# Minimum-cost sequence alignment, grouped-query attention, then a top-two mixture of experts

A Trainium2 kernel in raw Bass, and a series of changes to it. Each change is traced through the code, then its result is given.

The kernel aligns two sequences per batch by a cost recurrence, adds the aligned rows into X, and runs normalisation, grouped-query attention and a router over 8 batches of 256 rows. Attention is software-pipelined over 16 heads per batch: the tensor engine makes scores, the vector engine's `maxima` writes `Sm`, the scalar engine's `exps` reads it, and transposed probabilities feed the products in `PO`. The work around the heads (`prep` and `post` steps) is placed at fixed head numbers and passes through two PSUM slots `M`, counted by `s_mp` and `s_mf`. Router rows are scattered into per-expert lists in DRAM; each engine then loops over 256-row tiles of eight experts, loading `XS`, a view of `Sm`, and adding the weighted results into `out`. Every order between engines comes from explicit semaphores.

## The inputs

The reference program's inputs, by name, type and shape:

~~~text
x: float32 [8, 256, 256]
ctx_1024: float32 [8, 120, 256]
L0_ffn_norm1_w: float32 [256]
L0_ffn_Wq: float32 [256, 256]
L0_ffn_Wk: float32 [256, 64]
L0_ffn_Wv: float32 [256, 64]
L0_ffn_Wo: float32 [256, 256]
L0_ffn_norm2_w: float32 [256]
L0_ffn_router_w: float32 [256, 8]
L0_ffn_router_b: float32 [8]
L0_ffn_W1: float32 [8, 256, 1024]
L0_ffn_b1: float32 [8, 1024]
L0_ffn_W2: float32 [8, 256, 1024]
L0_ffn_b2: float32 [8, 1024]
L0_ffn_W3: float32 [8, 1024, 256]
L0_ffn_b3: float32 [8, 256]
~~~

## The kernel

This version passes the check below. Parts that the changes do not touch are left out, as marked.

~~~python
import concourse.bass as bass
from concourse import mybir
from contextlib import ExitStack
B, S, D = 8, 256, 256
T1 = 120
P = 128
NT = B * S // P
CW, NC = 32, 8
LANES = 16
SLOTS = T1 + NC
SB = 16
PADR = NC - 1
RROWS = PADR + SLOTS
BIG = 1e30
NH, NG, DK = 16, 4, 16
HPG = NH // NG
NE, F = 8, 1024
FC = F // P
GT = 256
CAP = B * S + GT
META = 4
RW = D + META
def xattn_moe_kernel(nc, A, out):
    fp32 = mybir.dt.float32
    f32r = mybir.dt.float32r
    u8 = mybir.dt.uint8
    i32 = mybir.dt.int32
    ALU = mybir.AluOpType
    ACT = mybir.ActivationFunctionType
    AX = mybir.AxisListType.X
    ctx = ExitStack()
    with ctx:
        def sb(name, shape, dt=fp32):
            return ctx.enter_context(nc.sbuf_tensor(name, shape, dt))
        def pb(name, shape, dt=fp32):
            return ctx.enter_context(nc.psum_tensor(name, shape, dt))
        def sem(name):
            return ctx.enter_context(nc.semaphore(name))
        kind = "Internal"
        dsk = nc.dram_tensor("dist_skewed", [SLOTS, P, CW], fp32, kind=kind).ap()
        rcost = nc.dram_tensor("cum_cost", [B, RROWS, S], fp32, kind=kind).ap()
        fptr = nc.dram_tensor("back_ptr", [B, T1, S], u8, kind=kind).ap()
        xs_rows = nc.dram_tensor("expert_rows", [NE * CAP, RW], fp32, kind=kind).ap()
        arena = sb("arena", [P, 30912])
        at = [0]
        def carve(rows, *shape, dt=fp32):
            n = 1
            for x in shape:
                n *= x
            if dt == u8:
                n //= 4
            v = arena[0:rows, at[0]:at[0] + n]
            at[0] += n
            if dt != fp32:
                v = v.bitcast(dt)
            if len(shape) == 3:
                return v.rearrange("p (a b c) -> p a b c", a=shape[0], b=shape[1])
            if len(shape) == 2:
                return v.rearrange("p (a b) -> p a b", a=shape[0])
            return v
        DS = carve(P, SLOTS, CW)
        SS = carve(P, SLOTS + 1, CW + 1)
        RA = carve(T1, B, S + 1)
        RB = carve(T1, B, S + 1)
        bigt = arena[:, at[0]:at[0] + 1024]
        FT = carve(B, T1, S, dt=u8)
        C = carve(T1, B, D)
        FV = carve(T1, B, S)
        HV = carve(T1, B, S)
# ... lines 70 to 74 left out
        LN = carve(P, 2, 2, D)
        lnT = carve(P, 2, 2 * S)
        sqT = carve(P, 2, 2 * S)
        cT2 = carve(P, 2, 2 * T1)
        dd = carve(T1, B, S)
        csq = carve(T1, D)
        Pm = DS[0:T1, 0:B * S // CW, :].rearrange("p t k -> p (t k)").rearrange("p (b j) -> p b j", b=B)
        at[0] = 0
        W1 = [carve(P, 2, F) for _ in range(2)]
        W2 = [carve(P, 2, F) for _ in range(2)]
        W3 = [carve(P, FC, D) for _ in range(2)]
        b3b = carve(P, NE, D)
        NR = 4
        Sm = carve(P, NR, 3 * P)
        Pe = carve(P, NR, 3 * P)
        PTs = carve(P, NR, 3 * P)
        Z = carve(P, 3, 2, D)
        XN = carve(P, 2, D)
        XR = carve(P, 2, D)
        V = carve(P, 2, 2, NG * DK)
        Oa = carve(P, 2, D)
        OaT = carve(P, 2, S)
        hT = carve(P, 2, S)
        ROW = carve(P, 2, 2, RW)
        X = sb("X", [P, NT, D])
        ident = sb("ident", [P, P])
        identr = sb("identr", [P, P], f32r)
        ones = sb("ones", [P, P])
        tri = sb("tri", [P, P])
# ... lines 104 to 116 left out
        E = sb("E", [B, T1])
        junk = sb("junk", [P, S])
        EI = sb("EI", [T1, B])
        HI = sb("HI", [T1, B])
        Pt = sb("Pt", [T1, 2, S])
        wqkv = sb("wqkv", [P, 2, D + 2 * NG * DK])
        wo = sb("wo", [P, 2, D])
        wr = sb("wr", [P, 2, NE])
# ... lines 125 to 131 left out
        QS = sb("QS", [P, 2, NH, 4, DK], f32r)
        KS = sb("KS", [P, 2, NG, 2, 4, DK], f32r)
        QT = sb("QT", [P, 2, NH // 2, S], f32r)
        KT = sb("KT", [P, 2, NG, S], f32r)
# ... lines 136 to 165 left out
        XS = Sm[:, :, :].rearrange("p a b -> p (a b)")[:, 0:2 * RW].rearrange("p (u w) -> p u w", u=2)
# ... lines 167 to 172 left out
        MT = sb("MT", [P, 2, META])
# ... lines 174 to 177 left out
        M = bank[0:2]
        SC = bank[2:4]
        XB, HB, YB = bank[0], bank[1:4], bank[4:6]
        PTp = bank[4:6]
        PO = bank[6:8]
# ... lines 183 to 213 left out
        def flat(t):
            return t[:, :, :].rearrange("p b j -> p (b j)")
# ... lines 216 to 247 left out
        s_padrow = sem("s_padrow")
        s_pad = sem("s_pad")
        s_regs = sem("s_regs")
        s_we = [sem("s_we0"), sem("s_we1")]
        s_bT = sem("s_bT")
        s_bTs = sem("s_bTs")
        s_xs = sem("s_xs")
        s_xsp = sem("s_xsp")
        s_xsT = sem("s_xsT")
        s_mt = sem("s_mt")
        s_hp = sem("s_hp")
        s_silu = sem("s_silu")
        s_hb = sem("s_hb")
        s_it = sem("s_it")
        s_yf = sem("s_yf")
        s_y = sem("s_y")
        s_wr = sem("s_wr")
        s_add = sem("s_add")
        s_added = sem("s_added")
        PREP = ["xt", "qkv0", "qkv1", "qt0", "qt1", "kt0", "qt2", "qt3", "kt1"]
        POST = ["ot", "y", "ht", "lg", "rk"]
        AT_PREP = {1: "xt", 3: "qkv0", 4: "qkv1", 6: "qt0", 8: "qt1", 9: "kt0", 11: "qt2", 13: "qt3", 14: "kt1"}
        AT_POST = {5: "ot", 7: "y", 10: "ht", 12: "lg", 15: "rk"}
        LATE_PREP = {4: "qkv0", 5: "qkv1"}
        LATE_POST = {9: "hn", 14: "weights"}
# ... lines 273 to 281 left out
        def read_out(engine, name, b):
            k = number[name, b]
            engine.wait_ge(s_mf[k % 2], k // 2 + 1)
        SHIFT = -4.0 * 1e9
        block = ctx.enter_context(nc.Block())
        NSB = SLOTS // SB
        @block.sync
        def _(sp):
# ... lines 290 to 293 left out
            for u in range(2):
                for t, w in ((cos, "cos"), (sin, "sin")):
                    sp.dma_start(t[:, u, :], A[w][u * P:(u + 1) * P, :]).then_inc(s_w, 16)
            for t, w, o, n in ((wqkv, "Wq", 0, D), (wqkv, "Wk", D, NG * DK), (wqkv, "Wv", D + NG * DK, NG * DK),
                               (wo, "Wo", 0, D), (wr, "router_w", 0, NE)):
                sp.dma_start(t[:, :, o:o + n], A[w].rearrange("(c p) n -> p c n", p=P)).then_inc(s_w, 16)
# ... lines 300 to 340 left out
                n = sp.value_load(regs[0:1, e:e + 1], min_val=0, max_val=B * S)
                sp.dma_start(xs_rows[bass.ds(n + e * CAP, GT), :].rearrange("(u p) w -> p u w", p=P),
                             padrow[:, :, :]).then_inc(s_pad, 16)
            sp.wait_ge(s_pad, 16 * NE)
            for q in range(2):
                sp.wait_ge(s_sct[q], 64 * B // 2)
            for e in range(NE):
                with sp.Fori(cum[e], cum[e + 1]) as i:
                    sp.wait_ge(s_xsT, i + 1)
                    sp.wait_ge(s_mt, i + 1)
                    row = nc.s_assert_within((i - cum[e]) * GT + e * CAP, e * CAP, e * CAP + B * S,
                                             skip_runtime_bounds_check_because="a list has B * S rows at most")
                    sp.dma_start(XS, xs_rows[bass.ds(row, GT), :].rearrange("(u p) w -> p u w", p=P)).then_inc(s_xs, 16)
        @block.gpsimd
        def _(pool):
            pool.memset(bigt[:, :], BIG).then_inc(s_cst, 1)
            pool.memset(ident[:, :], 0.0).then_inc(s_pool, 1)
            pool.memset(ones[:, :], 1.0)
            pool.memset(eps5[:, :], 1e-5)
# ... lines 360 to 363 left out
            pool.wait_ge(s_pool, 1)
            pool.affine_select(out=ident[:, :], in_=ident[:, :], compare_op=ALU.not_equal, fill=1.0,
                               base=0, pattern=[[-1, P]], channel_multiplier=1).then_inc(s_cst, 1)
            pool.memset(SS[:, 0, :], BIG).then_inc(s_pool, 1)
# ... lines 368 to 390 left out
            def link(ins):
                g[0] += 1
                ins.then_inc(s_g, 1)
                pool.wait_ge(s_g, g[0])
# ... lines 395 to 409 left out
            for b in range(B + 1):
                if b + 1 < B:
                    rope(b + 1)
                if b >= 1:
# ... lines 414 to 417 left out
                    for u in range(2):
                        for k in range(2):
                            pool.indirect_dma_start(xs_rows, bass.IndirectOffsetOnAxis(pos[:, q, u, k:k + 1], 0),
                                                    ROW[:, q, u, :], None).then_inc(s_sct[q], 16)
            pool.wait_ge(s_bout, 16 * (B + 1))
            pool.wait_ge(s_regs, 1)
            tiles = pool.value_load(regs[0:1, 2 * NE - 1:2 * NE], min_val=NE, max_val=8 * NE)
            with pool.Fori(0, tiles) as i:
                pool.wait_ge(s_y, i + 1)
                pool.sem_inc(s_padrow, 1)
                for u in range(2):
                    pool.indirect_dma_start(out, bass.IndirectOffsetOnAxis(ids[:, u:u + 1], 0),
                                            Yb[:, u, :], None, compute_op=ALU.add).then_inc(s_add, 16)
                pool.wait_ge(s_add, 32 * i + 32)
                pool.sem_inc(s_added, 1)
        @block.scalar
        def _(act):
# ... lines 435 to 457 left out
            def link(ins):
                n[0] += 1
                ins.then_inc(s_a, 1)
                act.wait_ge(s_a, n[0])
# ... lines 462 to 467 left out
            def weights(e):
                q = e % 2
                for t, w in ((W1, "W1"), (W2, "W2"), (W3, "W3")):
                    act.dma_start(t[q], A[w][e].rearrange("(c p) n -> p c n", p=P)).then_inc(s_we[q], 16)
# ... lines 472 to 475 left out
            def filled(name, b):
                k = number[name, b]
                act.wait_ge(s_mp, k + 1)
                return M[k % 2], s_mf[k % 2]
            def prep(name, b):
                q = b % 2
                if name == "xt":
                    m, free = filled(name, b)
                    if b:
                        act.wait_ge(s_mp, number["qkv1", b - 1] + 1)
                    act.activation(xrT[:, :, :], m[:, :, :], ACT.Copy).then_inc(free, 1)
                elif name in ("qkv0", "qkv1"):
                    u = int(name[3])
# ... lines 489 to 498 left out
                    act.activation(KS[:, u, :, 0, 0:2, :],
                                   pq[:, D:D + NG * DK].rearrange("p (h d) -> p h d", h=NG).unsqueeze(2).to_broadcast([P, NG, 2, DK]),
                                   ACT.Copy).then_inc(s_qv, 1)
                elif name in ("qt1", "qt3"):
                    m, free = filled(name, b)
# ... lines 504 to 506 left out
                    act.activation(QT[:, q, NH // 4:NH // 2, u * P:(u + 1) * P],
                                   flat(m).rearrange("p (a s) -> p a s", a=4), ACT.Copy).then_inc(free, 1)
            def post(name, b):
                q, z = b % 2, b % 3
                if name == "ot":
                    m, free = filled(name, b)
                    act.activation(OaT[:, :, :], m[:, :, :], ACT.Copy).then_inc(free, 1)
                elif name == "r3":
                    read_out(act, "y", b)
                    for u in range(2):
                        link(act.activation(ajunk[:, :], Z[:, z, u, :], ACT.Square, accum_out=ssq[:, u:u + 1]))
                    link(act.activation(lnq[:, :], ssq[:, :], ACT.Ln, bias=eps6[:, :], scale=1.0 / D))
                    act.activation(r3[:, :], lnq[:, :], ACT.Exp, scale=-0.5).then_inc(s_r3, 1)
                elif name == "ht":
                    m, free = filled(name, b)
                    act.activation(hT[:, :, :], m[:, :, :], ACT.Copy).then_inc(free, 1)
                elif name == "lg":
                    act.wait_ge(s_lg, b + 1)
                    act.activation(ed[:, :], ed[:, :], ACT.Exp).then_inc(s_ed, 1)
            def exps(g):
                q, h = (g // NH) % 2, g % NH
                act.wait_ge(s_mx, g + 1)
                if g >= NR:
                    act.wait_ge(s_ptp, g - NR + 1)
                r = g % NR
                act.activation(Pe[:, r, 0:P], Sm[:, r, 0:P], ACT.Exp, bias=nm[:, q, h, 0:1], scale=-1.0,
                               accum_out=rsum[:, q, h, 0:1])
                act.activation(Pe[:, r, P:3 * P], Sm[:, r, P:3 * P], ACT.Exp, bias=nm[:, q, h, 1:2], scale=-1.0,
                               accum_out=rsum[:, q, h, 1:2]).then_inc(s_exp, 1)
            def evac(g):
                act.wait_ge(s_ptp, g + 1)
                if g >= NR:
                    act.wait_ge(s_pv, g - NR + 1)
                act.activation(PTs[:, g % NR, :], flat(PTp[g % 2])[:, 0:3 * P], ACT.Copy).then_inc(s_pte[g % 2], 1)
            for name in PREP:
                prep(name, 0)
# ... lines 543 to 548 left out
                        post("r3", b - 1)
                    if g < B * NH:
                        exps(g)
                    if h in AT_PREP and b + 1 < B:
                        prep(AT_PREP[h], b + 1)
                    if h in AT_POST and b >= 1:
                        post(AT_POST[h], b - 1)
            act.wait_ge(s_bTs, 1)
            act.wait_ge(s_regs, 1)
            act.sem_inc(s_xsT, 1)
            cum = [0] + [act.value_load(regs[0:1, NE + e:NE + e + 1], min_val=e + 1, max_val=8 * (e + 1)) for e in range(NE)]
            for e in range(NE):
                if 1 <= e < NE - 1:
                    act.wait_ge(s_it, cum[e])
                    weights(e + 1)
                with act.Fori(cum[e], cum[e + 1]) as i:
                    act.wait_ge(s_xsp, i + 1)
                    act.activation(xsT[:, :, :], XB[:, :, :], ACT.Copy).then_inc(s_xsT, 1)
                    for f in range(FC):
                        act.wait_ge(s_hp, i * FC + f + 1)
                        act.wait_ge(s_hb, i * FC + f + 2)
                        act.activation(silu[:, f % 2, :], HB[f % 3][:, 0, :], ACT.Silu,
                                       bias=b1T[:, e, f:f + 1]).then_inc(s_silu, 1)
        @block.tensor
        def _(pe):
            pe.wait_ge(s_cst, 2)
            def dist(b):
                q = b % 2
                pe.wait_ge(s_lnT, b + 1)
                pe.wait_ge(s_cT, b + 1)
                if b >= 2:
                    pe.wait_ge(s_d2, b - 1)
                o = pD[q][0:T1, 0, :]
                for c in range(2):
                    pe.matmul(o, cT2[:, q, c * T1:(c + 1) * T1], lnT[:, q, c * S:(c + 1) * S], start=(c == 0), stop=False)
                    last = pe.matmul(o, ones[:, 0:T1], sqT[:, q, c * S:(c + 1) * S], start=False, stop=(c == 1))
                last.then_inc(s_d2p, 1)
            for b in range(B):
# ... lines 587 to 592 left out
                for c in range(2):
                    for u in range(2):
                        pe.transpose(pT[q][:, c, u * P:(u + 1) * P], LN[:, b % 2, u, c * P:(c + 1) * P], ident[:, :])
                for c in range(2):
                    last = pe.transpose(pC[q][:, c, 0:T1], C[:, b, c * P:(c + 1) * P], ident[0:T1, 0:T1])
                last.then_inc(s_lnp, 1)
                if b:
                    dist(b - 1)
            dist(B - 1)
            pe.wait_ge(s_e, 1)
            pe.transpose(pC[0][0:T1, 0, 0:B], E[:, :], ident[0:B, 0:B]).then_inc(s_ep, 1)
            for b in range(B):
                q = b % 2
# ... lines 606 to 614 left out
            for i in range(2):
                last = pe.transpose(bank[6][:, i, 0:NE * FC], brow[:, i, :], ident[0:NE * FC, 0:NE * FC])
            last.then_inc(s_bT, 1)
            def slot(name, b):
                k = number[name, b]
                if k < 2:
                    pe.wait_ge(s_x1, 2 * B)
                if k // 2:
                    pe.wait_ge(s_mf[k % 2], k // 2)
                return M[k % 2]
            def prep(name, b):
# ... lines 626 to 628 left out
                if name == "xt":
                    pe.wait_ge(s_xr, b + 1)
                    for c in range(2):
                        for u in range(2):
                            last = pe.transpose(m[:, c, u * P:(u + 1) * P], XR[:, u, c * P:(c + 1) * P], ident[:, :])
                elif name in ("qkv0", "qkv1"):
                    u = int(name[3])
                    read_out(pe, "xt", b)
                    for c in range(2):
                        last = pe.matmul(f[:, 0:D + 2 * NG * DK], xrT[:, c, u * P:(u + 1) * P], wqkv[:, c, :],
                                         start=(c == 0), stop=(c == 1))
                elif name[0] == "q":
                    i = int(name[2])
                    u, a = i // 2, i % 2
                    pe.wait_ge(s_split, 2 * b + u + 1)
                    for j in range(4):
                        h = 8 * a + 2 * j
                        last = pe.transpose(f[:, j * P:(j + 1) * P].bitcast(f32r),
                                            QS[:, u, h:h + 2, :, :].rearrange("p h a d -> p (h a d)"), identr[:, :])
                else:
                    u = int(name[2])
                    read_out(pe, f"qkv{u}", b)
                    for j in range(NG):
                        last = pe.transpose(f[:, j * P:(j + 1) * P].bitcast(f32r),
                                            KS[:, u, j, :, :, :].rearrange("p h a d -> p (h a d)"), identr[:, :])
                last.then_inc(s_mp, 1)
            def post(name, b):
                q, z = b % 2, b % 3
                m = slot(name, b)
                if name == "ot":
                    pe.wait_ge(s_oa, b + 1)
                    for c in range(2):
                        for u in range(2):
                            last = pe.transpose(m[:, c, u * P:(u + 1) * P], Oa[:, u, c * P:(c + 1) * P], ident[:, :])
                elif name == "y":
                    read_out(pe, "ot", b)
                    for u in range(2):
                        for c in range(2):
                            last = pe.matmul(m[:, u, :], OaT[:, c, u * P:(u + 1) * P], wo[:, c, :],
                                             start=(c == 0), stop=(c == 1))
                elif name == "ht":
                    pe.wait_ge(s_hn, b + 1)
                    for c in range(2):
                        for u in range(2):
                            last = pe.transpose(m[:, c, u * P:(u + 1) * P], ROW[:, q, u, c * P:(c + 1) * P], ident[:, :])
                elif name == "lg":
                    read_out(pe, "ht", b)
                    for u in range(2):
                        for c in range(2):
                            last = pe.matmul(m[:, 0, u * NE:(u + 1) * NE], hT[:, c, u * P:(u + 1) * P], wr[:, c, :],
                                             start=(c == 0), stop=(c == 1))
                else:
                    pe.wait_ge(s_oh, b + 1)
                    pe.matmul(m[:, 0, 0:NE], tri[:, :], oh[:, 0, :], start=True, stop=True)
                    pe.matmul(m[:, 0, NE:2 * NE], tri[:, :], oh[:, 1, :], start=True, stop=False)
                    pe.matmul(m[:, 0, NE:2 * NE], ones[:, :], oh[:, 0, :], start=False, stop=True)
                    pe.matmul(m[:, 0, 2 * NE:3 * NE], ones[:, :], oh[:, 0, :], start=True, stop=False)
                    last = pe.matmul(m[:, 0, 2 * NE:3 * NE], ones[:, :], oh[:, 1, :], start=False, stop=True)
                last.then_inc(s_mp, 1)
# ... lines 688 to 701 left out
            def turn(g):
                pe.wait_ge(s_exp, g + 1)
                if g >= 2:
                    pe.wait_ge(s_pte[g % 2], g // 2)
                f = flat(PTp[g % 2])
                for j in range(3):
                    last = pe.transpose(f[:, j * P:(j + 1) * P], Pe[:, g % NR, j * P:(j + 1) * P], ident[:, :])
                last.then_inc(s_ptp, 1)
            def pv(g):
                b, h = g // NH, g % NH
                q, grp, r = b % 2, h // HPG, g % NR
                pe.wait_ge(s_pte[g % 2], g // 2 + 1)
                if b >= 2 and h == 0:
                    pe.wait_ge(s_oa, b - 1)
                if g == 0:
                    pe.wait_ge(s_bTs, 1)
                o = slice(h * DK, (h + 1) * DK)
                kv = slice(grp * DK, (grp + 1) * DK)
                pe.matmul(PO[q][:, 0, o], PTs[:, r, 0:P], V[:, q, 0, kv], start=True, stop=True)
                pe.matmul(PO[q][:, 1, o], PTs[:, r, P:2 * P], V[:, q, 0, kv], start=True, stop=False)
# ... lines 722 to 739 left out
            for e in range(NE):
                q = e % 2
                pe.wait_ge(s_we[q], 48 * (e // 2 + 1))
                with pe.Fori(cum[e], cum[e + 1]) as i:
                    pe.wait_ge(s_xs, i * 16 + 16)
                    for c in range(2):
                        for u in range(2):
                            last = pe.transpose(XB[:, c, u * P:(u + 1) * P], XS[:, u, c * P:(c + 1) * P], ident[:, :])
                    last.then_inc(s_xsp, 1)
                    pe.wait_ge(s_xsT, i + 2)
                    for f in range(FC + 1):
                        if f < FC:
                            pe.wait_ge(s_hb, i * FC + f + 1)
                            for j, w in enumerate((W1, W2)):
                                for c in range(2):
                                    last = pe.matmul(HB[f % 3][:, j, :], w[q][:, c, f * P:(f + 1) * P], xsT[:, c, :],
                                                     start=(c == 0), stop=(c == 1))
                            last.then_inc(s_hp, 1)
                        if f:
                            pe.wait_ge(s_hb, i * FC + f + 3)
                            if f == 1:
                                pe.wait_ge(s_yf, i + 1)
                            for u in range(2):
                                last = pe.matmul(YB[u][:, 0, :], hbuf[:, f - 1, u * P:(u + 1) * P], W3[q][:, f - 1, :],
                                                 start=(f == 1), stop=(f == FC))
                    last.then_inc(s_it, 1)
        @block.vector
        def _(dve):
            n = [0]
            def link(ins):
                n[0] += 1
                ins.then_inc(s_v, 1)
                dve.wait_ge(s_v, n[0])
# ... lines 773 to 782 left out
            def d2(b):
                q = b % 2
                dve.wait_ge(s_d2p, b + 1)
                dve.wait_ge(s_aa, b + 1)
                dve.tensor_scalar(dd[:, b, :], pD[q][0:T1, 0, :], aa[:, b:b + 1], 0.0, ALU.add, ALU.max).then_inc(s_d2, 1)
            for b in range(B):
# ... lines 789 to 795 left out
                if b >= 2:
                    dve.wait_ge(s_d2p, b - 1)
                dve.tensor_scalar(cT2[:, q].rearrange("p (c i) -> p c i", c=2), pC[q][:, :, 0:T1], -2.0, None, ALU.mult).then_inc(s_cT, 1)
                if b:
                    d2(b - 1)
            d2(B - 1)
            dve.wait_ge(s_corner, 16)
            shift = [i + 1 if i % LANES != LANES - 1 else i for i in range(32)]
            for t in range(SLOTS):
                if t % (SLOTS // 4) == 0:
# ... lines 806 to 841 left out
            def add_x(b):
                dve.wait_ge(s_xp, b + 1)
                for u in range(2):
                    dve.tensor_tensor(X[:, 2 * b + u, :], X[:, 2 * b + u, :], pT[b % 2][:, u, :], ALU.add).then_inc(s_x1, 1)
            for b in range(B):
                link(dve.tensor_scalar(Pt[:, b % 2, :], iotah[0:T1, :], HI[:, b:b + 1], None, ALU.is_ge))
                dve.scalar_tensor_tensor(Pm[:, b, :], iota0[0:T1, :], EI[:, b:b + 1], Pt[:, b % 2, :],
                                         ALU.is_le, ALU.mult).then_inc(s_pm, 1)
# ... lines 850 to 859 left out
            dve.wait_ge(s_sq2, 1)
            link(dve.reciprocal(rs[:, :], sd[:, :]))
            link(dve.tensor_tensor(ms[:, :], mv[:, :, 1], rs[:, :], ALU.mult))
            dve.tensor_tensor(ms[:, :], ms[:, :], rs[:, :], ALU.mult).then_inc(s_st2, 1)
            dve.wait_ge(s_sq2, 2)
            link(dve.reciprocal(r2[:, :], sd[:, :]))
            dve.wait_ge(s_w, 16 * 12)
            dve.wait_ge(s_cst, 5)
            dve.wait_ge(s_padrow, 3)
            link(dve.tensor_copy(identr[:, :], ident[:, :]))
            dve.wait_ge(s_bT, 1)
            dve.tensor_copy(b1T[:, :, :].rearrange("p e f -> p (e f)"), bank[6][:, 0, 0:NE * FC])
            dve.tensor_copy(b2T[:, :, :].rearrange("p e f -> p (e f)"), bank[6][:, 1, 0:NE * FC]).then_inc(s_bTs, 1)
            def norms(b):
                z = b % 3
                if b >= 3:
                    dve.wait_ge(s_base, b - 2)
                for u in range(2):
                    t = 2 * b + u
# ... lines 879 to 886 left out
            def filled(name, b):
                k = number[name, b]
                dve.wait_ge(s_mp, k + 1)
                return M[k % 2], s_mf[k % 2]
            def prep(name, b):
                q = b % 2
                if name in ("qkv0", "qkv1"):
# ... lines 894 to 896 left out
                    dve.wait_ge(s_qv, 2 * b + u + 1)
                    dve.tensor_tensor(QS[:, u, :, 1:4:2, :],
                                      pq[:, 0:D].rearrange("p (h d) -> p h d", h=NH).unsqueeze(2).to_broadcast([P, NH, 2, DK]),
                                      QS[:, u, :, 0:4:2, :].bitcast(fp32), ALU.subtract).then_inc(s_split, 1)
                    link(dve.tensor_tensor(KS[:, u, :, 0, 2:4, :],
                                           pq[:, D:D + NG * DK].rearrange("p (h d) -> p h d", h=NG).unsqueeze(2).to_broadcast([P, NG, 2, DK]),
                                           KS[:, u, :, 0, 0:2, :].bitcast(fp32), ALU.subtract))
                    dve.tensor_copy(KS[:, u, :, 1, :, :].rearrange("p g a d -> p g (a d)"),
                                    KS[:, u, :, 0, :, :].rearrange("p g a d -> p g (a d)").bitcast(fp32)).then_inc(s_mf[k % 2], 1)
                elif name in ("qt0", "qt2"):
                    m, free = filled(name, b)
                    u = int(name[2]) // 2
                    if b >= 2:
                        dve.wait_ge(s_sc, NH * (b - 1))
                    dve.tensor_copy(QT[:, q, 0:NH // 4, u * P:(u + 1) * P],
                                    flat(m).rearrange("p (a s) -> p a s", a=4)).then_inc(free, 1)
                elif name in ("kt0", "kt1"):
                    m, free = filled(name, b)
                    u = int(name[2])
                    dve.tensor_copy(KT[:, q, :, u * P:(u + 1) * P],
                                    flat(m).rearrange("p (a s) -> p a s", a=4)).then_inc(free, 1)
            def post(name, b):
                q, z = b % 2, b % 3
                if name == "oa":
                    dve.wait_ge(s_exp, NH * (b + 1))
                    link(dve.reciprocal(rinv[:, :, :], rsum[:, q, :, :]))
                    dve.wait_ge(s_pv, NH * (b + 1))
                    if b:
                        dve.wait_ge(s_mp, number["ot", b - 1] + 1)
                    dve.tensor_tensor(Oa[:, :, :].rearrange("p u (h d) -> p u h d", h=NH),
                                      PO[q][:, :, :].rearrange("p u (h d) -> p u h d", h=NH),
                                      rinv[:, :, :].rearrange("p h u -> p u h").unsqueeze(3).to_broadcast([P, 2, NH, DK]),
                                      ALU.mult).then_inc(s_oa, 1)
                elif name == "y":
                    m, free = filled(name, b)
                    dve.tensor_tensor(Z[:, z, :, :], Z[:, z, :, :], m[:, :, :], ALU.add).then_inc(free, 1)
                elif name == "hn":
                    dve.wait_ge(s_r3, b + 1)
                    if b >= 2:
                        dve.wait_ge(s_sct[q], 64 * (b // 2))
                    for u in range(2):
                        last = dve.scalar_tensor_tensor(ROW[:, q, u, 0:D], Z[:, z, u, :], r3[:, u:u + 1], n2w[:, :], ALU.mult, ALU.mult)
                    last.then_inc(s_hn, 1)
                elif name == "lg":
                    m, free = filled(name, b)
                    bc = lambda t: t.unsqueeze(2).to_broadcast([P, 2, NE])
                    d8 = down8[:, :].unsqueeze(1).to_broadcast([P, 2, NE])
                    l3 = m[:, 0, 0:2 * NE].rearrange("p (u e) -> p u e", u=2)
                    ins = dve.tensor_tensor(lg[:, :, :], l3, rbias[:, :].unsqueeze(1).to_broadcast([P, 2, NE]), ALU.add)
                    ins.then_inc(free, 1)
                    read_out(dve, "lg", b)
                    for k, (src, one) in enumerate(((lg, oh1), (lg2, oh2))):
                        link(dve.tensor_reduce(m12[:, :, k], src[:, :, :], AX, ALU.max))
                        link(dve.tensor_tensor(eq[:, :, :], src[:, :, :], bc(m12[:, :, k]), ALU.is_equal))
                        link(dve.tensor_tensor(eq[:, :, :], eq[:, :, :], d8, ALU.mult))
                        link(dve.tensor_reduce(wm[:, :], eq[:, :, :], AX, ALU.max))
                        link(dve.tensor_tensor(one[:, :, :], eq[:, :, :], bc(wm[:, :]), ALU.is_equal))
                        if k == 0:
                            dve.tensor_scalar(ROW[:, q, :, D + 1], wm[:, :], -1.0, float(NE), ALU.mult, ALU.add)
                            link(dve.scalar_tensor_tensor(lg2[:, :, :].rearrange("p u e -> p (u e)"), oh1[:, :, :].rearrange("p u e -> p (u e)"), -3e38,
                                                          lg[:, :, :].rearrange("p u e -> p (u e)"), ALU.mult, ALU.add))
                    dve.tensor_tensor(oh[:, :, :], oh1[:, :, :], oh2[:, :, :], ALU.add).then_inc(s_oh, 1)
                    dve.tensor_tensor(ed[:, :], m12[:, :, 1], m12[:, :, 0], ALU.subtract).then_inc(s_lg, 1)
                elif name == "weights":
                    dve.wait_ge(s_ed, b + 1)
                    link(dve.tensor_scalar(dn[:, :], ed[:, :], 1.0, None, ALU.add))
                    link(dve.reciprocal(dn[:, :], dn[:, :]))
                    link(dve.tensor_tensor(ROW[:, q, :, D + 3], ed[:, :], dn[:, :], ALU.mult))
                    dve.tensor_tensor(ROW[:, q, :, D + 2], dn[:, :], ROW[:, q, :, D + 3], ALU.subtract)
                    dve.tensor_copy(ROW[:, q, :, D], idf[:, 2 * b:2 * b + 2])
                elif name == "rk":
                    m, free = filled(name, b)
                    link(dve.tensor_tensor(pose[:, :, :], m[:, 0, 0:2 * NE].rearrange("p (u e) -> p u e", u=2),
                                           cntE[:, :].unsqueeze(1).to_broadcast([P, 2, NE]), ALU.add))
                    dve.tensor_tensor(cntE[:, :], m[:, 0, 2 * NE:3 * NE], cntE[:, :], ALU.add).then_inc(free, 1)
                    read_out(dve, "rk", b)
                    for k, one in enumerate((oh1, oh2)):
                        link(dve.tensor_tensor(eq[:, :, :], pose[:, :, :], one[:, :, :], ALU.mult))
                        link(dve.tensor_reduce(posf[:, :, k], eq[:, :, :], AX, ALU.add))
                    dve.tensor_copy(pos[:, q, :, :], posf[:, :, :]).then_inc(s_pos, 1)
            def maxima(g):
                q, h, r = (g // NH) % 2, g % NH, g % NR
                dve.wait_ge(s_sc, g + 1)
                if g >= NR:
                    dve.wait_ge(s_exp, g - NR + 1)
                f = flat(SC[g % 2])
                dve.tensor_tensor_reduce(Sm[:, r, 0:P], f[:, 0:P], mask[:, 0:P], -(DK ** -0.5), 3e38, ALU.add, ALU.min,
                                         nm[:, q, h, 0:1])
                dve.tensor_tensor_reduce(Sm[:, r, P:3 * P], f[:, P:3 * P], mask[:, P:3 * P], -(DK ** -0.5), 3e38, ALU.add, ALU.min,
                                         nm[:, q, h, 1:2]).then_inc(s_mx, 1)
            def evac(g):
                dve.wait_ge(s_ptp, g + 1)
                if g >= NR:
                    dve.wait_ge(s_pv, g - NR + 1)
                dve.tensor_copy(PTs[:, g % NR, :], flat(PTp[g % 2])[:, 0:3 * P]).then_inc(s_pte[g % 2], 1)
            norms(0)
            for name in PREP:
                prep(name, 0)
            for b in range(B + 1):
                for h in range(NH):
# ... lines 997 to 1001 left out
                    if h == 5 and b >= 1:
                        post("oa", b - 1)
                    if g < B * NH:
                        maxima(g)
# ... lines 1006 to 1013 left out
                        post(AT_POST[h], b - 1)
            link(dve.tensor_tensor(fcum[:, :], cntE[0:1, :], ecap[0:1, :], ALU.subtract))
            link(dve.tensor_copy(regs[0:1, 0:NE], fcum[:, :]))
            link(dve.tensor_scalar(fcum[:, :], fcum[:, :], 1.0, float(GT - 1), ALU.max, ALU.add))
            link(dve.tensor_copy(icnt[:, :], fcum[:, :]))
            link(dve.tensor_scalar(icnt[:, :], icnt[:, :], 8, None, ALU.arith_shift_right))
            link(dve.tensor_copy(fcum[:, :], icnt[:, :]))
            link(dve.tensor_tensor_scan(fcum[:, :], fcum[:, :], ones[0:1, 0:NE], 0.0, ALU.add, ALU.mult))
            dve.tensor_copy(regs[0:1, NE:2 * NE], fcum[:, :]).then_inc(s_regs, 1)
            dve.sem_inc(s_mt, 1)
            dve.sem_inc(s_hb, 3)
            dve.sem_inc(s_yf, 1)
            dve.sem_inc(s_added, 1)
            dve.wait_ge(s_bout, 16 * (B + 1))
            dve.wait_ge(s_b, 48)
            dve.wait_ge(s_regs, 1)
            cum = [0] + [dve.value_load(regs[0:1, NE + e:NE + e + 1], min_val=e + 1, max_val=8 * (e + 1)) for e in range(NE)]
            for e in range(NE):
                with dve.Fori(cum[e], cum[e + 1]) as i:
                    dve.wait_ge(s_xs, i * 16 + 16)
                    dve.tensor_copy(MT[:, :, :], XS[:, :, D:RW]).then_inc(s_mt, 1)
                    for f in range(FC):
                        dve.wait_ge(s_silu, i * FC + f + 1)
                        dve.scalar_tensor_tensor(hbuf[:, f, :], HB[f % 3][:, 1, :], b2T[:, e, f:f + 1], silu[:, f % 2, :],
                                                 ALU.add, ALU.mult).then_inc(s_hb, 1)
                    dve.wait_ge(s_added, i + 1)
                    dve.tensor_copy(ids[:, :], MT[:, :, 0])
                    dve.tensor_scalar(wrow[:, :], MT[:, :, 1], float(e), None, ALU.is_equal).then_inc(s_wr, 1)
                    dve.wait_ge(s_wr, i * 3 + 1)
                    dve.tensor_tensor(wrow[:, :], wrow[:, :], MT[:, :, 2], ALU.mult).then_inc(s_wr, 1)
                    dve.wait_ge(s_wr, i * 3 + 2)
                    dve.tensor_tensor(wrow[:, :], wrow[:, :], MT[:, :, 3], ALU.add).then_inc(s_wr, 1)
                    dve.wait_ge(s_it, i + 1)
                    for u in range(2):
                        last = dve.tensor_tensor(Yt[:, u, :], YB[u][:, 0, :], b3b[:, e, :], ALU.add)
                    last.then_inc(s_yf, 1)
                    dve.wait_ge(s_yf, i + 2)
                    dve.wait_ge(s_wr, i * 3 + 3)
                    for u in range(2):
                        last = dve.tensor_scalar(Yb[:, u, :], Yt[:, u, :], wrow[:, u:u + 1], None, ALU.mult)
                    last.then_inc(s_y, 1)
def kernel(**inputs):
# ... lines 1056 to 1060 left out
    def give(name, a):
        a = np.ascontiguousarray(a)
        arrays[f"in_{name}"] = a
        A[name] = nc.dram_tensor(f"in_{name}", a.shape, mybir.dt.from_np(a.dtype), kind="ExternalInput").ap()
# ... lines 1065 to 1069 left out
    theta = (1.0 / np.float32(10000.0) ** (np.arange(half, dtype=np.float32) / np.float32(half))).astype(np.float32)
    angle = np.arange(S, dtype=np.float32)[:, None] * theta[None, :]
    give("cos", np.cos(angle).astype(np.float32))
    give("sin", np.sin(angle).astype(np.float32))
# ... lines 1074 to 1076 left out
    out = nc.dram_tensor("out", (B * S + GT, D), mybir.dt.float32, kind="ExternalOutput").ap()
# ... lines 1078 to 1081 left out
~~~

## The check

Each version is built for the chip and then run in the instruction-level simulator with its race detector on. The run must end, and the outputs must be finite and agree with the reference within bounds. A version can fail by a data race (a PSUM bank conflict among them), a semaphore race, a deadlock, NaN or inf, wrong values, a read of memory that it has not written, or a refusal by the build. The simulator fills memory that was never written with NaN and refuses most reads of bytes that still belong to an earlier tile.

## Change 1, to the kernel above

~~~diff
--- before.py
+++ after.py
@@ -254,7 +254,6 @@
         s_xs = sem("s_xs")
         s_xsp = sem("s_xsp")
         s_xsT = sem("s_xsT")
-        s_mt = sem("s_mt")
         s_hp = sem("s_hp")
         s_silu = sem("s_silu")
         s_hb = sem("s_hb")
@@ -347,7 +346,6 @@
             for e in range(NE):
                 with sp.Fori(cum[e], cum[e + 1]) as i:
                     sp.wait_ge(s_xsT, i + 1)
-                    sp.wait_ge(s_mt, i + 1)
                     row = nc.s_assert_within((i - cum[e]) * GT + e * CAP, e * CAP, e * CAP + B * S,
                                              skip_runtime_bounds_check_because="a list has B * S rows at most")
                     sp.dma_start(XS, xs_rows[bass.ds(row, GT), :].rearrange("(u p) w -> p u w", p=P)).then_inc(s_xs, 16)
@@ -555,15 +553,12 @@
                         post(AT_POST[h], b - 1)
             act.wait_ge(s_bTs, 1)
             act.wait_ge(s_regs, 1)
-            act.sem_inc(s_xsT, 1)
             cum = [0] + [act.value_load(regs[0:1, NE + e:NE + e + 1], min_val=e + 1, max_val=8 * (e + 1)) for e in range(NE)]
             for e in range(NE):
                 if 1 <= e < NE - 1:
                     act.wait_ge(s_it, cum[e])
                     weights(e + 1)
                 with act.Fori(cum[e], cum[e + 1]) as i:
-                    act.wait_ge(s_xsp, i + 1)
-                    act.activation(xsT[:, :, :], XB[:, :, :], ACT.Copy).then_inc(s_xsT, 1)
                     for f in range(FC):
                         act.wait_ge(s_hp, i * FC + f + 1)
                         act.wait_ge(s_hb, i * FC + f + 2)
@@ -643,14 +638,14 @@
                     pe.wait_ge(s_split, 2 * b + u + 1)
                     for j in range(4):
                         h = 8 * a + 2 * j
-                        last = pe.transpose(f[:, j * P:(j + 1) * P].bitcast(f32r),
-                                            QS[:, u, h:h + 2, :, :].rearrange("p h a d -> p (h a d)"), identr[:, :])
+                        last = pe.transpose(f[:, j * P:(j + 1) * P],
+                                            QS[:, u, h:h + 2, :, :].rearrange("p h a d -> p (h a d)").bitcast(fp32), ident[:, :])
                 else:
                     u = int(name[2])
                     read_out(pe, f"qkv{u}", b)
                     for j in range(NG):
-                        last = pe.transpose(f[:, j * P:(j + 1) * P].bitcast(f32r),
-                                            KS[:, u, j, :, :, :].rearrange("p h a d -> p (h a d)"), identr[:, :])
+                        last = pe.transpose(f[:, j * P:(j + 1) * P],
+                                            KS[:, u, j, :, :, :].rearrange("p h a d -> p (h a d)").bitcast(fp32), ident[:, :])
                 last.then_inc(s_mp, 1)
             def post(name, b):
                 q, z = b % 2, b % 3
@@ -747,6 +742,7 @@
                             last = pe.transpose(XB[:, c, u * P:(u + 1) * P], XS[:, u, c * P:(c + 1) * P], ident[:, :])
                     last.then_inc(s_xsp, 1)
                     pe.wait_ge(s_xsT, i + 2)
+                    pe.wait_ge(s_yf, i + 1)
                     for f in range(FC + 1):
                         if f < FC:
                             pe.wait_ge(s_hb, i * FC + f + 1)
@@ -757,8 +753,6 @@
                             last.then_inc(s_hp, 1)
                         if f:
                             pe.wait_ge(s_hb, i * FC + f + 3)
-                            if f == 1:
-                                pe.wait_ge(s_yf, i + 1)
                             for u in range(2):
                                 last = pe.matmul(YB[u][:, 0, :], hbuf[:, f - 1, u * P:(u + 1) * P], W3[q][:, f - 1, :],
                                                  start=(f == 1), stop=(f == FC))
@@ -1020,7 +1014,7 @@
             link(dve.tensor_copy(fcum[:, :], icnt[:, :]))
             link(dve.tensor_tensor_scan(fcum[:, :], fcum[:, :], ones[0:1, 0:NE], 0.0, ALU.add, ALU.mult))
             dve.tensor_copy(regs[0:1, NE:2 * NE], fcum[:, :]).then_inc(s_regs, 1)
-            dve.sem_inc(s_mt, 1)
+            dve.sem_inc(s_xsT, 1)
             dve.sem_inc(s_hb, 3)
             dve.sem_inc(s_yf, 1)
             dve.sem_inc(s_added, 1)
@@ -1031,7 +1025,9 @@
             for e in range(NE):
                 with dve.Fori(cum[e], cum[e + 1]) as i:
                     dve.wait_ge(s_xs, i * 16 + 16)
-                    dve.tensor_copy(MT[:, :, :], XS[:, :, D:RW]).then_inc(s_mt, 1)
+                    dve.tensor_copy(MT[:, :, :], XS[:, :, D:RW])
+                    dve.wait_ge(s_xsp, i + 1)
+                    dve.tensor_copy(xsT[:, :, :], XB[:, :, :]).then_inc(s_xsT, 1)
                     for f in range(FC):
                         dve.wait_ge(s_silu, i * FC + f + 1)
                         dve.scalar_tensor_tensor(hbuf[:, f, :], HB[f % 3][:, 1, :], b2T[:, e, f:f + 1], silu[:, f % 2, :],
~~~

The change moves the copy of XB into xsT from the scalar to the vector engine, removes s_mt, waits on s_yf before the f loop, and transposes QS and KS as fp32 against ident. Two things are to be checked: whether s_xsT alone holds each load of XS until all readers of Sm and XS are done, and whether the fp32 transposes give QT and KT the same values.

`XS` views the first `2 * RW` = 520 columns of `Sm`, which `maxima` writes and `exps` reads. The count starts at `dve.sem_inc(s_xsT, 1)`, after the vector engine's attention loop; there `post("oa", b - 1)` for the last batch waits for `s_exp` at 16 * 8 = 128, so every `exps`, and each `maxima` before it, has finished. In tile i the vector engine copies `MT` out of `XS`, waits for `s_xsp` at i + 1, which the last transpose of `XS` adds, and copies `xsT`. The Trainium skill's PSUM page calls this queue strict FIFO, so `s_xsT` at i + 2 covers both readers, and the next load waits for that number. The `s_yf` increment of tile i - 1 precedes that copy, so the moved wait is met, and the vector engine's wait for `s_it` at i in that tile puts the copy after the matmuls that read the old `xsT`.

For the transposes, `.bitcast(fp32)` reads the same bits of `QS` and `KS`, and `pe.wait_ge(s_cst, 2)` covers `ident`. The same page of the Trainium skill has transposes write the input dtype uncast, and the copies read `flat(m)` as fp32 in either form. `QT` and `KT` keep their values.

Verdict: it passes the check.

Result: the version passed the check.

## Change 2, on top of change 1

This one passes the check and is taken as given; a later change starts from it.

~~~diff
--- before.py
+++ after.py
@@ -638,14 +638,14 @@
                     pe.wait_ge(s_split, 2 * b + u + 1)
                     for j in range(4):
                         h = 8 * a + 2 * j
-                        last = pe.transpose(f[:, j * P:(j + 1) * P],
-                                            QS[:, u, h:h + 2, :, :].rearrange("p h a d -> p (h a d)").bitcast(fp32), ident[:, :])
+                        last = pe.transpose(f[:, j * P:(j + 1) * P].bitcast(f32r),
+                                            QS[:, u, h:h + 2, :, :].rearrange("p h a d -> p (h a d)"), identr[:, :])
                 else:
                     u = int(name[2])
                     read_out(pe, f"qkv{u}", b)
                     for j in range(NG):
-                        last = pe.transpose(f[:, j * P:(j + 1) * P],
-                                            KS[:, u, j, :, :, :].rearrange("p h a d -> p (h a d)").bitcast(fp32), ident[:, :])
+                        last = pe.transpose(f[:, j * P:(j + 1) * P].bitcast(f32r),
+                                            KS[:, u, j, :, :, :].rearrange("p h a d -> p (h a d)"), identr[:, :])
                 last.then_inc(s_mp, 1)
             def post(name, b):
                 q, z = b % 2, b % 3
@@ -911,7 +911,7 @@
                                     flat(m).rearrange("p (a s) -> p a s", a=4)).then_inc(free, 1)
             def post(name, b):
                 q, z = b % 2, b % 3
-                if name == "oa":
+                if name == "ot":
                     dve.wait_ge(s_exp, NH * (b + 1))
                     link(dve.reciprocal(rinv[:, :, :], rsum[:, q, :, :]))
                     dve.wait_ge(s_pv, NH * (b + 1))
@@ -924,7 +924,6 @@
                 elif name == "y":
                     m, free = filled(name, b)
                     dve.tensor_tensor(Z[:, z, :, :], Z[:, z, :, :], m[:, :, :], ALU.add).then_inc(free, 1)
-                elif name == "hn":
                     dve.wait_ge(s_r3, b + 1)
                     if b >= 2:
                         dve.wait_ge(s_sct[q], 64 * (b // 2))
~~~

## Change 3, on top of change 2

~~~diff
--- before.py
+++ after.py
@@ -911,7 +911,7 @@
                                     flat(m).rearrange("p (a s) -> p a s", a=4)).then_inc(free, 1)
             def post(name, b):
                 q, z = b % 2, b % 3
-                if name == "ot":
+                if name == "oa":
                     dve.wait_ge(s_exp, NH * (b + 1))
                     link(dve.reciprocal(rinv[:, :, :], rsum[:, q, :, :]))
                     dve.wait_ge(s_pv, NH * (b + 1))
@@ -924,6 +924,7 @@
                 elif name == "y":
                     m, free = filled(name, b)
                     dve.tensor_tensor(Z[:, z, :, :], Z[:, z, :, :], m[:, :, :], ALU.add).then_inc(free, 1)
+                elif name == "hn":
                     dve.wait_ge(s_r3, b + 1)
                     if b >= 2:
                         dve.wait_ge(s_sct[q], 64 * (b // 2))
~~~

The change renames the vector engine's "ot" branch of post to "oa" and splits the ROW computation out of "y" into its own "hn" branch. Two things are to be checked: whether the vector schedule calls both "oa" and "hn" once for every batch, and whether s_oa and s_hn are incremented in time for the tensor engine's "ot" and "ht" without a cycle of waits.

The line `if h == 5 and b >= 1:` with `post("oa", b - 1)` stands in `for b in range(B + 1)`, so "oa" is called once for each of batches 0 to 7. The renamed branch answers it, and "ot" from `AT_POST` now falls through the vector engine's `post`. `LATE_POST` names "hn" at 9. The diff leaves the schedule of the kernel above, where this branch feeds `s_hn` to the tensor engine's "ht" in every batch; that kernel ends, so the calls are there.

When "oa" runs for batch b - 1, `maxima` through 16b + 4, or all 128 for the last batch, are issued, past the 16b whose `s_exp` it awaits. "ot" then waits for `s_oa` at b, "y" for "ot", and "r3" for the `s_mf` of "y" at 7. By 9 `maxima(16b + 8)`, where there is one, is issued too, so "hn" holds back less than the joined branch, and "ht" follows at 10. No wait points back at a later step. The wait for `s_exp` at 128 still precedes `dve.sem_inc(s_xsT, 1)`, so the first load of `XS` stays behind the last `exps`.

Verdict: it passes the check.

Result: the version passed the check.

## Change 4, to the kernel above

~~~diff
--- before.py
+++ after.py
@@ -1020,7 +1020,7 @@
             link(dve.tensor_copy(fcum[:, :], icnt[:, :]))
             link(dve.tensor_tensor_scan(fcum[:, :], fcum[:, :], ones[0:1, 0:NE], 0.0, ALU.add, ALU.mult))
             dve.tensor_copy(regs[0:1, NE:2 * NE], fcum[:, :]).then_inc(s_regs, 1)
-            dve.sem_inc(s_mt, 1)
+            dve.sem_inc(s_xsT, 1)
             dve.sem_inc(s_hb, 3)
             dve.sem_inc(s_yf, 1)
             dve.sem_inc(s_added, 1)
@@ -1031,7 +1031,9 @@
             for e in range(NE):
                 with dve.Fori(cum[e], cum[e + 1]) as i:
                     dve.wait_ge(s_xs, i * 16 + 16)
-                    dve.tensor_copy(MT[:, :, :], XS[:, :, D:RW]).then_inc(s_mt, 1)
+                    dve.tensor_copy(MT[:, :, :], XS[:, :, D:RW])
+                    dve.wait_ge(s_xsp, i + 1)
+                    dve.tensor_copy(xsT[:, :, :], XB[:, :, :]).then_inc(s_xsT, 1)
                     for f in range(FC):
                         dve.wait_ge(s_silu, i * FC + f + 1)
                         dve.scalar_tensor_tensor(hbuf[:, f, :], HB[f % 3][:, 1, :], b2T[:, e, f:f + 1], silu[:, f % 2, :],
~~~

The change makes the vector engine add the starting increment of s_xsT and copy XB into xsT with an increment of s_xsT, and drops its increments of s_mt. Two things are to be checked: whether s_xsT counts exactly one finished xsT per tile across the scalar and vector engines, and whether s_mt reaches i + 1 at each wait in the sync engine's expert loop.

`act.sem_inc(s_xsT, 1)` and the scalar engine's copy of `XB` into `xsT`, with its `.then_inc(s_xsT, 1)`, are untouched. The vector engine adds a start increment and a copy of its own, so `s_xsT` has two starting increments and two per tile, where its waits are numbered for one of each. The scalar engine's start follows its wait for `s_regs`; the vector engine's start follows the copy that gives `s_regs` and does not wait for the scalar engine's start. The two are unordered. At i = 0 `sp.wait_ge(s_xsT, i + 1)` asks for 1, which either engine can supply, so the wait does not say whose work is done. That is a semaphore race. The tensor engine's `pe.wait_ge(s_xsT, i + 2)` is also full from the two starts, before `xsT` holds a tile.

`s_mt` loses both its start increment and the one on the `MT` copy, while `sp.wait_ge(s_mt, i + 1)` stays and needs 1 against a count of 0. This second fault would park the sync engine before any load of `XS`, but it stands one line after the `s_xsT` wait, so the race is met first.

Verdict: it fails with a semaphore race.

Result: the version failed with a semaphore race.

~~~text
SemaphoreRace: SP (I-378) waits for semaphore $185 s_xsT >= 1, which can be met by DVE (I-8358) (incremented it to 1) and also by Activation (I-1896) (incremented it to 2): on hardware the wait may pass after either.
~~~
